# Reordering of the pipelined layer-0 step: the next image's first two skip matmuls and its inverse transform move to the step's end, and the first two norms move earlier

A Trainium2 kernel in raw Bass, reviewed for correctness before it was run.

## The reference

~~~python
import numpy as np
import jax
import jax.numpy as jnp
def _softmax(x, axis=-1):
    return jax.nn.softmax(x, axis=axis)
def _gelu(x):
    return jax.nn.gelu(x, approximate=True)
def _silu(x):
    return jax.nn.silu(x)
def _sigmoid(x):
    return jax.nn.sigmoid(x)
def _layernorm(x, axis=-1, eps=1e-5):
    m = jnp.mean(x, axis=axis, keepdims=True)
    v = jnp.var(x, axis=axis, keepdims=True)
    return (x - m) / jnp.sqrt(v + eps)
def _scatter_add(tgt, idx, src, axis=0):
    return tgt.at[idx].add(src)
def _segment_sum(src, seg, n):
    return jax.ops.segment_sum(src, seg, n)
kernel_name = 'mk_conv_preact_d2_conv_nchw64_95040a'
def setup_inputs(seed: int = 0):
    np.random.seed(seed)
    _w = jnp.asarray
    def _rec_inputs():
        import jax
        import jax.numpy as jnp
        _gk = jax.random.key(seed)
        x = -0.0003929 + 0.9999 * jax.random.normal(jax.random.fold_in(_gk, 1), (16, 64, 128, 128), jnp.float32)
        return x
    x = _rec_inputs()
    def _L0_conv_setup():
        import jax, jax.numpy as jnp
        import numpy as np
        from jax import lax
        B, C, H, W = (16, 64, 128, 128)
        NH = 4
        OPH = C // NH
        MX, MY = (16, 16 // 2 + 1)
        NP1, NP2 = (1000, 500)
        WIN = 3
        HID = 32
        EPS = 1e-05
        def _gelu(x):
            return jax.nn.gelu(x, approximate=False)
        key = jax.random.key(seed)
        ks = jax.random.split(key, 24)
        n = lambda k, s, sc=1.0: jax.random.normal(k, s, jnp.float32) * sc
        return {'x': n(ks[0], (B, C, H, W)), 'se_table': n(ks[1], (NP1, C)), 'se_proj_w': n(ks[2], (C, C), 0.02), 'se_proj_b': jnp.zeros((C,), jnp.float32), 'mhf_wr': n(ks[3], (NH, C, OPH, MX, MY), 0.01), 'mhf_wi': n(ks[4], (NH, C, OPH, MX, MY), 0.01), 'mhf_bias': jnp.zeros((C, 1, 1), jnp.float32), 'sp_table': n(ks[5], (NP2, C)), 'sp_wr': n(ks[6], (C, MX, MY), 0.01), 'sp_wi': n(ks[7], (C, MX, MY), 0.01), 'gate_w1': n(ks[8], (HID, C), 0.05), 'gate_b1': jnp.zeros((HID,), jnp.float32), 'gate_w2': n(ks[9], (3, HID), 0.05), 'gate_b2': jnp.zeros((3,), jnp.float32), 'skip_w': n(ks[10], (C, C), 0.02), 'skip_b': jnp.zeros((C,), jnp.float32), 'mlp_w1': n(ks[11], (2 * C, C), 0.02), 'mlp_b1': jnp.zeros((2 * C,), jnp.float32), 'mlp_w2': n(ks[12], (C, 2 * C), 0.02), 'mlp_b2': jnp.zeros((C,), jnp.float32), 'norm_w': jnp.ones((C,), jnp.float32), 'norm_b': jnp.zeros((C,), jnp.float32)}
    _L0_conv_all = _L0_conv_setup()
    _L0_conv_in = {k: v for k, v in _L0_conv_all.items() if k in ('se_table', 'se_proj_w', 'se_proj_b', 'mhf_wr', 'mhf_wi', 'mhf_bias', 'sp_table', 'sp_wr', 'sp_wi', 'gate_w1', 'gate_b1', 'gate_w2', 'gate_b2', 'skip_w', 'skip_b', 'mlp_w1', 'mlp_b1', 'mlp_w2', 'mlp_b2', 'norm_w', 'norm_b', )}
    del _L0_conv_all
    def _L1_conv_setup():
        import jax, jax.numpy as jnp
        import numpy as np
        EPS = 1e-05
        key = jax.random.key(seed)
        k0, k1 = jax.random.split(key, 2)
        N, C, H, W = (16, 64, 224, 224)
        O, KH = (64, 3)
        x = jax.random.normal(k0, (N, C, H, W), jnp.float32)
        gamma = jnp.ones((C,), jnp.float32)
        beta = jnp.zeros((C,), jnp.float32)
        std = np.sqrt(2.0 / (O * KH * KH)).astype(np.float32)
        weight = jax.random.normal(k1, (O, C, KH, KH), jnp.float32) * std
        alpha = jnp.ones((O, 1, 1, 1), jnp.float32)
        return {'x': x, 'gamma': gamma, 'beta': beta, 'weight': weight, 'alpha': alpha}
    _L1_conv_all = _L1_conv_setup()
    _L1_conv_in = {k: v for k, v in _L1_conv_all.items() if k in ('gamma', 'beta', 'weight', 'alpha', )}
    del _L1_conv_all
    return {
        "x": x,
        "L0_conv_se_table": _L0_conv_in["se_table"],
        "L0_conv_se_proj_w": _L0_conv_in["se_proj_w"],
        "L0_conv_se_proj_b": _L0_conv_in["se_proj_b"],
        "L0_conv_mhf_wr": _L0_conv_in["mhf_wr"],
        "L0_conv_mhf_wi": _L0_conv_in["mhf_wi"],
        "L0_conv_mhf_bias": _L0_conv_in["mhf_bias"],
        "L0_conv_sp_table": _L0_conv_in["sp_table"],
        "L0_conv_sp_wr": _L0_conv_in["sp_wr"],
        "L0_conv_sp_wi": _L0_conv_in["sp_wi"],
        "L0_conv_gate_w1": _L0_conv_in["gate_w1"],
        "L0_conv_gate_b1": _L0_conv_in["gate_b1"],
        "L0_conv_gate_w2": _L0_conv_in["gate_w2"],
        "L0_conv_gate_b2": _L0_conv_in["gate_b2"],
        "L0_conv_skip_w": _L0_conv_in["skip_w"],
        "L0_conv_skip_b": _L0_conv_in["skip_b"],
        "L0_conv_mlp_w1": _L0_conv_in["mlp_w1"],
        "L0_conv_mlp_b1": _L0_conv_in["mlp_b1"],
        "L0_conv_mlp_w2": _L0_conv_in["mlp_w2"],
        "L0_conv_mlp_b2": _L0_conv_in["mlp_b2"],
        "L0_conv_norm_w": _L0_conv_in["norm_w"],
        "L0_conv_norm_b": _L0_conv_in["norm_b"],
        "L1_conv_gamma": _L1_conv_in["gamma"],
        "L1_conv_beta": _L1_conv_in["beta"],
        "L1_conv_weight": _L1_conv_in["weight"],
        "L1_conv_alpha": _L1_conv_in["alpha"],
    }
def reference(x, L0_conv_se_table, L0_conv_se_proj_w, L0_conv_se_proj_b, L0_conv_mhf_wr, L0_conv_mhf_wi, L0_conv_mhf_bias, L0_conv_sp_table, L0_conv_sp_wr, L0_conv_sp_wi, L0_conv_gate_w1, L0_conv_gate_b1, L0_conv_gate_w2, L0_conv_gate_b2, L0_conv_skip_w, L0_conv_skip_b, L0_conv_mlp_w1, L0_conv_mlp_b1, L0_conv_mlp_w2, L0_conv_mlp_b2, L0_conv_norm_w, L0_conv_norm_b, L1_conv_gamma, L1_conv_beta, L1_conv_weight, L1_conv_alpha):
    import jax
    import jax.numpy as jnp
    def _L0_conv_ref(x, se_table, se_proj_w, se_proj_b, mhf_wr, mhf_wi, mhf_bias, sp_table, sp_wr, sp_wi, gate_w1, gate_b1, gate_w2, gate_b2, skip_w, skip_b, mlp_w1, mlp_b1, mlp_w2, mlp_b2, norm_w, norm_b):
        import jax, jax.numpy as jnp
        import numpy as np
        from jax import lax
        B, C, H, W = (16, 64, 128, 128)
        NH = 4
        OPH = C // NH
        MX, MY = (16, 16 // 2 + 1)
        NP1, NP2 = (1000, 500)
        WIN = 3
        HID = 32
        EPS = 1e-05
        def _gelu(x):
            return jax.nn.gelu(x, approximate=False)
        Bc, Cc, Hc, Wc = x.shape
        pooled = lax.reduce_window(x, 0.0, lax.add, (1, 1, WIN, WIN), (1, 1, 1, 1), 'SAME') / float(WIN * WIN)
        hash_vals = jnp.abs(pooled).sum(axis=1)
        idx = jnp.clip((hash_vals * 100.0).astype(jnp.int32) % NP1, 0, NP1 - 1)
        emb = se_table[idx]
        spatial_out = jnp.einsum('bhwc,oc->bohw', emb, se_proj_w) + se_proj_b[None, :, None, None]
        xf = jnp.fft.rfft2(x, axes=(-2, -1), norm='ortho')
        fH, fW = (xf.shape[-2], xf.shape[-1])
        mx, my = (min(MX, fH), min(MY, fW))
        xf_lo = xf[:, :, :mx, :my]
        wt = (mhf_wr + 1j * mhf_wi)[:, :, :, :mx, :my]
        of = jnp.einsum('biXY,hioXY->bhoXY', xf_lo, wt)
        of = of.reshape(Bc, Cc, mx, my)
        freq = jnp.zeros((Bc, Cc, fH, fW), jnp.complex64).at[:, :, :mx, :my].set(of)
        mhf_out = jnp.fft.irfft2(freq, s=(Hc, Wc), axes=(-2, -1), norm='ortho') + mhf_bias[None]
        mag = jnp.abs(xf_lo).mean(axis=(1, 2, 3))
        idx2 = jnp.clip((mag * 1000.0).astype(jnp.int32) % NP2, 0, NP2 - 1)
        mod = sp_table[idx2]
        fw = (sp_wr + 1j * sp_wi)[:, :mx, :my]
        weighted = xf_lo * fw[None] * mod[:, :, None, None]
        freq2 = jnp.zeros((Bc, Cc, fH, fW), jnp.complex64).at[:, :, :mx, :my].set(weighted)
        spectral_out = jnp.fft.irfft2(freq2, s=(Hc, Wc), axes=(-2, -1), norm='ortho')
        g = mhf_out.mean(axis=(2, 3))
        hgate = _gelu(g @ gate_w1.T + gate_b1)
        wts = jax.nn.softmax(hgate @ gate_w2.T + gate_b2, axis=-1)
        a, b, c = (wts[:, i][:, None, None, None] for i in range(3))
        fused = a * spatial_out + b * mhf_out + c * spectral_out
        x_skip = jnp.einsum('bihw,oi->bohw', x, skip_w) + skip_b[None, :, None, None]
        y = fused + x_skip
        mu = y.mean(axis=(1, 2, 3), keepdims=True)
        var = y.var(axis=(1, 2, 3), keepdims=True)
        yn = (y - mu) * lax.rsqrt(var + EPS)
        yn = yn * norm_w[None, :, None, None] + norm_b[None, :, None, None]
        h1 = _gelu(jnp.einsum('bihw,oi->bohw', yn, mlp_w1) + mlp_b1[None, :, None, None])
        h2 = jnp.einsum('bihw,oi->bohw', h1, mlp_w2) + mlp_b2[None, :, None, None]
        return y + h2
    def _L1_conv_ref(x, gamma, beta, weight, alpha):
        import jax, jax.numpy as jnp
        import numpy as np
        EPS = 1e-05
        mean = x.mean(axis=(0, 2, 3), keepdims=True)
        var = x.var(axis=(0, 2, 3), keepdims=True)
        out = (x - mean) * jax.lax.rsqrt(var + EPS)
        out = out * gamma[None, :, None, None] + beta[None, :, None, None]
        a = jnp.where(out >= 0, 1.0, -1.0).astype(x.dtype)
        bw = jnp.where(weight >= 0, 1.0, -1.0) * alpha
        bw = jax.lax.stop_gradient(bw - weight) + weight
        y = jax.lax.conv_general_dilated(a, bw, window_strides=(1, 1), padding=((1, 1), (1, 1)), dimension_numbers=('NCHW', 'OIHW', 'NCHW'))
        return y + x
    def _gn(v, G=32, eps=1e-5):
        B_, C_, H_, W_ = v.shape
        g = v.reshape(B_, G, C_ // G, H_, W_)
        m = jnp.mean(g, axis=(2, 3, 4), keepdims=True)
        s = jnp.var(g, axis=(2, 3, 4), keepdims=True)
        return ((g - m) / jnp.sqrt(s + eps)).reshape(v.shape)
    def _ln_c(v, eps=1e-6):
        m = jnp.mean(v, axis=1, keepdims=True)
        s = jnp.var(v, axis=1, keepdims=True)
        return (v - m) / jnp.sqrt(s + eps)
    def _ln_t(v, eps=1e-5):
        m = jnp.mean(v, axis=-1, keepdims=True)
        s = jnp.var(v, axis=-1, keepdims=True)
        return (v - m) / jnp.sqrt(s + eps)
    def _to_tokens(v):
        B_, C_, H_, W_ = v.shape
        return v.reshape(B_, C_, H_ * W_).transpose(0, 2, 1)
    def _from_tokens(t, like):
        B_, C_, H_, W_ = like.shape
        return t.transpose(0, 2, 1).reshape(B_, C_, H_, W_)
    x = x + _L0_conv_ref(_gn(x), L0_conv_se_table, L0_conv_se_proj_w, L0_conv_se_proj_b, L0_conv_mhf_wr, L0_conv_mhf_wi, L0_conv_mhf_bias, L0_conv_sp_table, L0_conv_sp_wr, L0_conv_sp_wi, L0_conv_gate_w1, L0_conv_gate_b1, L0_conv_gate_w2, L0_conv_gate_b2, L0_conv_skip_w, L0_conv_skip_b, L0_conv_mlp_w1, L0_conv_mlp_b1, L0_conv_mlp_w2, L0_conv_mlp_b2, L0_conv_norm_w, L0_conv_norm_b)
    x = x + _L1_conv_ref(_gn(x), L1_conv_gamma, L1_conv_beta, L1_conv_weight, L1_conv_alpha)
    return x
_drawn_inputs = setup_inputs
def setup_inputs(seed=0):
    import zlib
    import numpy as np
    out = dict(_drawn_inputs(seed))
    spreads = {'L0_conv_se_proj_b': (0.0, 0.307),
     'L0_conv_mhf_bias': (0.0, 0.1),
     'L0_conv_gate_b1': (0.0, 0.32),
     'L0_conv_gate_b2': (0.0, 0.1),
     'L0_conv_skip_b': (0.0, 0.1),
     'L0_conv_mlp_b1': (0.0, 0.1),
     'L0_conv_mlp_b2': (0.0, 0.456),
     'L0_conv_norm_w': (1.0, 0.2),
     'L0_conv_norm_b': (0.0, 0.356),
     'L1_conv_gamma': (1.0, 0.2),
     'L1_conv_beta': (0.0, 0.1),
     'L1_conv_alpha': (1.0, 0.2)}
    factors = {'L0_conv_sp_table': 2.942,
     'L0_conv_sp_wr': 3.601,
     'L0_conv_sp_wi': 3.59,
     'L0_conv_gate_w1': 4.08}
    for name, (base, spread) in spreads.items():
        noise = np.random.default_rng([zlib.crc32(name.encode()), seed]).standard_normal(out[name].shape)
        drawn = base * np.exp(spread * noise) if base else spread * noise
        out[name] = jnp.asarray(drawn.astype(out[name].dtype))
    for name, factor in factors.items():
        out[name] = (out[name] * factor).astype(out[name].dtype)
    return out
~~~

## The kernel before

This version passed the check below.

Parts that the change does not touch are left out, as marked.

~~~python
from contextlib import ExitStack
import concourse.bass as bass
from concourse import mybir
F32 = mybir.dt.float32
BF16 = mybir.dt.bfloat16
I32 = mybir.dt.int32
U32 = mybir.dt.uint32
ALU = mybir.AluOpType
ACT = mybir.ActivationFunctionType
AX = mybir.AxisListType
B, C, H, W = 16, 64, 128, 128
P = 128
PAIRS = H // 2
QUADS = 16
QC = 512
ROWS_Q = H // QUADS
CHUNKS = 4
QPC = QUADS // CHUNKS
MX, MY = 16, 9
MODES = MX * MY
NP1, NP2 = 1000, 500
HID = 2 * C
GH = 32
ENTRY_ROWS = NP1 // 8
EPS = 1e-5
PAD_ROWS = QPC * ROWS_Q + 2
SPEC_K = 2 * MY
RING = 4
EARLY_MLP = 8
EARLY_STATS = 8
MOD_AFTER = 12
PADW = W + 2
LINKS = 170
CONST_COLS = dict(ident=P, band=P, group=P, mean=P, zeros=C, dft_w=32, dft_h=3 * 32,
                  inv_h=2 * P, inv_w=QC, rank=1)
PARAM_COLS = dict(skip=P, up=2 * P, down=C, gate1=GH, gate2=3, gate_b1=1, gate_b2=3,
                  norm_w2=1, down_b2=1, mhf_b=1, mhf_row=C, skip_b=1, fr=MODES, fi=MODES, gamma=1, beta=1, alpha=1)
SETUP_COLS = dict(table=NP1, proj=C, proj_b=C, up_raw=P, norm_b=1, norm_w=1, up_b=1)
CONV_COLS = dict(weight=9 * C, channel=P)
# ... lines 40 to 45 left out
def fused_layers(nc, x_in, consts_in, params_in, setup_in, mhf_in, sp_table_in, conv_in, out):
# ... lines 47 to 51 left out
    with ctx:
        def sb(name, shape, dt=F32):
            return ctx.enter_context(nc.sbuf_tensor(name, shape, dt))
        def pb(name, shape):
            return ctx.enter_context(nc.psum_tensor(name, shape, F32))
        def sem(name):
            return ctx.enter_context(nc.semaphore(name))
        x1_dram = nc.dram_tensor("x1_dram", [B, P, PAIRS * W], F32).ap()
        stats_dram = nc.dram_tensor("stats_dram", [B, P, 2], F32).ap()
        table_dram = nc.dram_tensor("table_dram", [NP1, C], F32).ap()
        waves_dram = nc.dram_tensor("waves_dram", [H, SPEC_K, C], F32).ap()
        rows_dram = nc.dram_tensor("rows_dram", [H, 2 * MY, C], F32).ap()
# ... lines 64 to 115 left out
        def cst(name, rows_=P):
            a, b = const_at[name]
            return consts[0:rows_, a:b]
        def par(name, rows_=P):
            a, b = param_at[name]
            return params[0:rows_, a:b]
# ... lines 122 to 179 left out
        s_inv = sem("s_inv")
        s_rows = sem("s_rows")
        s_rows_out = sem("s_rows_out")
        s_lines = sem("s_lines")
        s_gathered = [sem(f"s_gathered{r}") for r in range(RING)]
        s_scaled = sem("s_scaled")
        s_y_mm = sem("s_y_mm")
        s_y = sem("s_y")
        s_y_stats = sem("s_y_stats")
        s_ln_parts = sem("s_ln_parts")
        s_ln_sums = sem("s_ln_sums")
        s_ln_done = sem("s_ln_done")
        s_up = sem("s_up")
        s_hidden = sem("s_hidden")
        s_down = sem("s_down")
        s_z = sem("s_z")
        s_x1 = sem("s_x1")
        s_x1_stats = sem("s_x1_stats")
        s_mv = sem("s_mv")
        s_mv_out = sem("s_mv_out")
        s_all_stats = sem("s_all_stats")
        s_bn_in = sem("s_bn_in")
        s_bn_sums = sem("s_bn_sums")
        s_bn_var = sem("s_bn_var")
        s_bn_root = sem("s_bn_root")
        s_bn_done = sem("s_bn_done")
        s_x1_in = [sem(f"s_x1_in{k}") for k in range(CHUNKS)]
        s_pre_sign = sem("s_pre_sign")
        s_shortcut = sem("s_shortcut")
        s_signed = sem("s_signed")
        s_shifted = sem("s_shifted")
        s_conv = sem("s_conv")
        s_out = sem("s_out")
        s_out_stored = [sem(f"s_out_stored{k}") for k in range(CHUNKS)]
        s_passed = {e: sem(f"s_passed_{n}") for n, e in (("sync", nc.sync), ("pool", nc.gpsimd), ("pe", nc.tensor),
                                                         ("act", nc.scalar), ("dve", nc.vector))}
        def whole_step():
            up, down, y_, stats = ([(name, q) for q in range(QUADS)] for name in ("up", "down", "y", "stats"))
            later_stats = [("later_stats", q) for q in range(EARLY_STATS)]
            order = [("lines", 0)]
            late_stats = stats[EARLY_STATS:]
            for k in range(EARLY_MLP):
                order += [up[k]] + ([down[k - 1]] if k else [])
                order += {0: late_stats[0:3], 1: late_stats[3:6], 2: late_stats[6:8], 3: [("gn_parts", 0)],
                          4: [("gn_sums", 0)], 5: [("gn_root", 0)], 6: [("gn", 0)]}.get(k, [])
                if k in (3, 6):
                    order += [y_[k // 3 - 1]]
            order += [("norm", 0), ("norm", 1), down[EARLY_MLP - 1]]
            for t in range(QUADS + 4):
                if 2 <= t < QUADS:
                    order += [("norm", t)]
                if 1 <= t <= QUADS:
                    order += [("turn", t - 1)]
                if 2 <= t < QUADS + 2:
                    order += [("dft1", t - 2)]
                if 3 <= t < QUADS + 3:
                    order += [("box", t - 3)]
                if 4 <= t:
                    order += [("hash", t - 4)]
                if t % 4 == 3:
                    order += [y_[2 + t // 4]]
            order += [up[8], ("t2", 0), ("index", 0), y_[7], up[9], down[8], ("dft2", 0), ("magnitude", 0),
                      up[10], down[9], y_[8], *later_stats[0:2], up[11], down[10],
                      ("magnitude_sum", 0), ("mix", 0),
                      ("gate_mean", 0), y_[9], up[12], down[11], ("gate_hidden", 0), y_[10], *later_stats[2:4],
                      ("gate_weights", 0), up[13], down[12], ("coef", 0), y_[11], *later_stats[4:6],
                      up[14], down[13], ("coef_turn", 0), y_[12], up[15], down[14], *later_stats[6:8],
                      y_[13], ("inverse", 0), down[15], ("x1_sum", 0), ("reload", 0), y_[14],
                      y_[15], ("ln", 0)]
            for k in range(CHUNKS):
                order.insert(order.index(y_[4 * k + 3]) + 1, ("load", k))
            for q in range(QUADS):
                at = order.index(y_[q])
                order.insert(min(at + 4, order.index(y_[q + 1])) if q < QUADS - 1 else at + 1, ("y_out", q))
                order.insert(at - 2, ("y_scale", q))
            return order
        OF_PREV = ("up", "down", "x1_sum")
        OF_THIS = ("lines", "y", "y_scale", "y_out", "reload", "ln")
        OF_LATER = ("load", "later_stats")
        def step_order(prev, this, nxt, later):
            order = [t for t in whole_step() if (
                prev if t[0] in OF_PREV else this if t[0] in OF_THIS else later if t[0] in OF_LATER else nxt)]
            if nxt and not this:
                order = [("stats", q) for q in range(EARLY_STATS)] + [t for t in order if t[0] != "load"]
            return order
        class Image:
            def __init__(self, base, k):
                self.n = base * 2 + k
                self.least = 2 + k if not isinstance(base, int) else self.n
                self.side = k % 2
                self.before = base + k // 2
            def at(self, per, c):
                if isinstance(self.n, int):
                    return self.n * per + c
                return self.n * per + max(c, -self.least * per)
        def wait(eng, s, value):
            if not isinstance(value, int) or value > 0:
                eng.wait_ge(s, value)
        def held_wait(eng, s, value):
            wait(eng, s, value)
            if not isinstance(value, int):
                eng.sem_inc(s_passed[eng], 1)
        LOOPS = (B - 4) // 2 - 1
        def steps(eng, run):
            def one(base, n, i=0, k=0):
                images = [Image(base, n + d) if not isinstance(base, int) or 0 <= 2 * base + n + d < B else None
                          for d in range(4)]
                run(step_order(*[m is not None for m in images]), *images, i, k)
            for n in range(-2, 2):
                one(0, n)
            with eng.Fori(1, LOOPS + 1) as i:
                for k in range(2):
                    one(i, k, i, k)
            for n in range(2 * LOOPS + 2, B):
                one(0, n)
        def kept(image):
            return image is not None and isinstance(image.n, int) and image.n >= B - 2
        def source(image):
            return image.n - 2 if not isinstance(image.n, int) or image.n >= 2 else image.n + B - 2
        def conv_steps(eng, run):
            run(None, Image(0, 0))
# ... lines 301 to 308 left out
        CONV_BANKS = 4
# ... lines 310 to 320 left out
        def chunk_cols(k):
            return slice(k * QPC * QC, (k + 1) * QPC * QC)
        def quad_cols(q):
            return slice(q * QC, (q + 1) * QC)
        block = ctx.enter_context(nc.Block())
        @block.sync
        def _(sp):
# ... lines 328 to 331 left out
            def rows_of(t, n_image, parity, j0, n):
                return t[bass.ds(n_image, 1), :, :, :].rearrange(
                    "a c (j t) w -> a t c j w", t=2)[0, parity, :, j0:j0 + n, :]
            def load(image, k):
                held_wait(sp, s_loaded[k], image.at(32, 0))
                for parity in range(2):
                    sp.dma_start(
                        xs[parity * C:(parity + 1) * C, image.side, chunk_cols(k)].rearrange(
                            "p (j w) -> p j w", w=W),
                        rows_of(x_in, image.n, parity, k * 16, 16)).then_inc(s_loaded[k], 16)
            def reload(image, q):
                held_wait(sp, s_x1_stats, image.at(QUADS, q + 1 - RING))
                if kept(image) and (q >= RING or image.n == B - 1):
                    sp.wait_ge(s_x1, image.at(QUADS, q + 1 - RING))
                else:
                    held_wait(sp, s_stored[q % RING], image.at(16 * QUADS // RING, 16 * (q // RING)))
                for parity in range(2):
                    sp.dma_start(
                        x1_ring[parity * C:(parity + 1) * C, q % RING, :].rearrange("p (j w) -> p j w", w=W),
                        rows_of(x_in, image.n, parity, 4 * q, 4)).then_inc(s_reloaded[q % RING], 16)
            def store(image, q):
                held_wait(sp, s_x1, image.at(QUADS, q + 1))
                sp.dma_start(x1_dram[bass.ds(image.n, 1)].rearrange("a p n -> (a p) n")[:, quad_cols(q)],
                             x1_ring[:, q % RING, :]).then_inc(s_stored[q % RING], 16)
# ... lines 356 to 361 left out
            def run(tasks, prev, this, nxt, later, i, k_):
                for name, q in tasks:
# ... lines 364 to 381 left out
                    if name == "x1_sum" and not kept(prev):
                        held_wait(sp, s_mv, prev.at(1, 1))
                        sp.dma_start(stats_dram[bass.ds(prev.n, 1)].rearrange("a p n -> (a p) n"),
                                     mv_out[:, prev.side, :]).then_inc(s_mv_out, 16)
                    if name == "dft1" and q % QPC == QPC - 1:
                        g = q // QPC
                        if g == 0:
                            wait(sp, s_t2, nxt.at(16, 0))
                        sp.wait_ge(s_waves, nxt.at(CHUNKS, g + 1))
                        for t in range(QPC):
# ... lines 392 to 400 left out
                    if name == "inverse":
                        held_wait(sp, s_rows, nxt.at(1, 1))
                        wait(sp, s_lines, nxt.at(64, 0))
                        sp.dma_start(rows_dram.rearrange("h k c -> h (k c)"), rows).then_inc(s_rows_out, 16)
                    if name == "lines":
                        held_wait(sp, s_rows_out, this.at(16, 16))
                        wait(sp, s_y_mm, this.at(QUADS, 0))
                        for j in range(4):
                            src = rows_dram.rearrange("(j r) k c -> j k r c", j=4)[j]
# ... lines 410 to 413 left out
            for r in range(RING):
                sp.wait_ge(s_stored[r], 16 * (B - 2) * QUADS // RING)
            def load_x1(image, k):
                held_wait(sp, s_out_stored[k], image.at(32, -32))
                held_wait(sp, s_x1_in[k], image.at(16, -32))
                sp.dma_start(xs[:, image.side, chunk_cols(k)],
                             x1_dram[bass.ds(source(image), 1)].rearrange("a p n -> (a p) n")[:, chunk_cols(k)]
                             ).then_inc(s_x1_in[k], 16)
            def store_out(image, k):
                held_wait(sp, s_out, image.at(QUADS, (k + 1) * QPC))
                for parity in range(2):
                    sp.dma_start(
                        rows_of(out, source(image), parity, k * 16, 16),
                        xs[parity * C:(parity + 1) * C, image.side, chunk_cols(k)].rearrange(
                            "p (j w) -> p j w", w=W)).then_inc(s_out_stored[k], 16)
            def store_and_load(base, n):
# ... lines 430 to 437 left out
                for n in range(2):
                    store_and_load(i, n)
            for n in range(2):
                for k in range(CHUNKS):
                    store_out(Image((B - 2) // 2, n), k)
            for k in range(CHUNKS):
                sp.wait_ge(s_out_stored[k], 32 * B)
        @block.gpsimd
        def _(pool):
            pool.wait_ge(s_table_out, 16)
            def run(tasks, prev, this, nxt, later, i, k_):
                mine = [t for t in tasks if t[0] == "y"]
                mine[MOD_AFTER:MOD_AFTER] = [t for t in tasks if t[0] == "magnitude_sum"]
                for name, q in mine:
                    if name == "y":
                        slot = q % RING
                        pool.wait_ge(s_index, this.at(1, 1))
                        held_wait(pool, s_y_mm, this.at(QUADS, q - RING + 1))
                        for r in range(ROWS_Q):
                            h = q * ROWS_Q + r
                            pool.indirect_dma_start(
                                out=gathered[:, slot, r, :], out_offset=None, in_=table_dram,
                                in_offset=bass.IndirectOffsetOnAxis(ap=index[:, this.side, h:h + 1], axis=0),
                            ).then_inc(s_gathered[slot], 16)
                    if name == "magnitude_sum":
                        held_wait(pool, s_mod_index, nxt.at(1, 1))
                        pool.indirect_dma_start(
                            out=mod[:, :], out_offset=None,
                            in_=sp_table_in.rearrange("n (c a) -> (n c) a", a=1),
                            in_offset=bass.IndirectOffsetOnAxis(ap=small_u[:, 0:1], axis=0),
                        ).then_inc(s_mod, 16)
            steps(pool, run)
        @block.tensor
        def _(pe):
            pe.wait_ge(s_consts, 64)
            tab = first("table", C)
            for k in range(8):
                last = nc.tensor.matmul(p_turn[0:ENTRY_ROWS, k * C:(k + 1) * C],
                                        tab[:, k * ENTRY_ROWS:(k + 1) * ENTRY_ROWS], first("proj", C),
                                        start=True, stop=True)
            last.then_inc(s_setup_pe, 1)
            a = setup_at["norm_b"][0]
            nc.tensor.matmul(p_misc[:, 0:2], first("up_raw", C), setup[0:C, a:a + 2],
                             start=True, stop=True).then_inc(s_setup_pe, 1)
            pe.wait_ge(s_setup_ready, 1)
            def run(tasks, prev, this, nxt, later, i, k_):
                for name, q in tasks:
                    if name == "up":
                        pe.wait_ge(s_ln_done, prev.at(1, 1))
                        if q == EARLY_MLP and nxt is not None:
                            pe.wait_ge(s_waves, nxt.at(CHUNKS, CHUNKS))
                        for half in range(2):
                            wait(pe, s_hidden, prev.at(2 * QUADS, 2 * q + half - 1))
                            nc.tensor.matmul(p_up[half][:, :], par("up")[:, half * P:(half + 1) * P],
                                             y[:, quad_cols(q)], start=True, stop=True).then_inc(s_up, 1)
                    if name == "down":
                        wait(pe, s_x1, prev.at(QUADS, q - 1 if 0 < q < EARLY_MLP else q))
                        for half in range(2):
                            pe.wait_ge(s_hidden, prev.at(2 * QUADS, 2 * q + half + 1))
                            nc.tensor.matmul(down_bank(q)[half * C:(half + 1) * C, :], par("down"),
                                             hidden[:, q % 2, half, :], start=True, stop=True).then_inc(s_down, 1)
                    if name == "y":
                        out_y = p_y[q % 2]
                        wait(pe, s_y, this.at(QUADS, q - 1))
                        if q == 0:
                            pe.wait_ge(s_lines, this.at(64, 64))
                        nc.tensor.matmul(out_y[:, :], par("skip"), xs[:, this.side, quad_cols(q)],
                                         start=True, stop=False, skip_group_check=True)
                        nc.tensor.matmul(out_y[:, :], lines[:, q, :], cst("inv_w"),
                                         start=False, stop=False, skip_group_check=True)
                        pe.wait_ge(s_scaled, this.at(QUADS, q + 1))
                        for j in range(4):
                            last = nc.tensor.matmul(
                                out_y[:, j * P:(j + 1) * P],
                                gathered[:, q % RING, 2 * j:2 * j + 2, :].rearrange("p r c -> p (r c)"),
                                cst("ident"), start=False, stop=(j == 3), is_transpose=True,
                                skip_group_check=True)
                        last.then_inc(s_y_mm, 1)
                    if name == "ln":
                        pe.wait_ge(s_ln_parts, this.at(1, 1))
                        if prev is not None:
                            pe.wait_ge(s_x1, prev.at(QUADS, QUADS))
                        nc.tensor.matmul(p_down[:, 0:2], cst("mean"), ln[:, 0:2],
                                         start=True, stop=True).then_inc(s_ln_sums, 1)
                    if name == "gn_sums":
                        if this is not None:
                            pe.wait_ge(s_rows, this.at(1, 1))
                        pe.wait_ge(s_gn_parts, nxt.at(1, 1))
                        nc.tensor.matmul(p_misc[:, 0:2], cst("group"), gn[:, nxt.side, 0:2],
                                         start=True, stop=True).then_inc(s_gn_sums, 1)
                    if name == "turn":
                        pe.wait_ge(s_normed, nxt.at(QUADS, q + 1))
                        wait(pe, s_xT, nxt.at(QUADS, q - 1))
                        if q == 0:
                            wait(pe, s_rows, nxt.at(1, 0))
                        if q == 0 and prev is not None:
                            pe.wait_ge(s_x1, prev.at(QUADS, EARLY_MLP))
                        for j in range(4):
                            col = q * QC + j * P
                            last = nc.tensor.transpose(turn_banks[q % 2][:, j * P:(j + 1) * P],
                                                       xs[:, nxt.side, col:col + P], cst("ident"))
                        last.then_inc(s_turned, 1)
                    if name == "box":
                        pe.wait_ge(s_hbox, nxt.at(QUADS, q + 1))
                        wait(pe, s_hashed, nxt.at(QUADS, q - 1))
                        nc.tensor.matmul(box_banks[q % 2][:, :], cst("band"), hbox[:, q % 2, :],
                                         start=True, stop=True).then_inc(s_boxed, 1)
                    if name == "dft1":
                        pe.wait_ge(s_xT, nxt.at(QUADS, q + 1))
                        wait(pe, s_waves, nxt.at(CHUNKS, q // QPC - 1))
                        if q % QPC == 0 and q < 2 * QPC and prev is not None:
                            pe.wait_ge(s_hidden, prev.at(2 * QUADS, 2 * EARLY_MLP))
                        t = q % QPC
                        nc.tensor.matmul(p_up[q // QPC % 2][32 * t:32 * (t + 1), :], cst("dft_w"),
                                         ring_quad(q), start=True, stop=True).then_inc(s_dft1, 1)
                    if name == "dft2":
                        pe.wait_ge(s_hashed, nxt.at(QUADS, QUADS))
                        pe.wait_ge(s_t2, nxt.at(16, 16))
                        for ky in range(MY):
                            for half in range(2):
                                for part in range(2):
                                    m = cst("dft_h")[:, (half + part) * 32:(half + part + 1) * 32]
                                    last = nc.tensor.matmul(
                                        p_misc[half * C:(half + 1) * C, ky * 32:(ky + 1) * 32],
                                        t2[:, part * MY + ky, :], m, start=(part == 0), stop=(part == 1))
                        last.then_inc(s_dft2, 1)
                    if name == "mix":
                        pe.wait_ge(s_spec, nxt.at(1, 1))
                        for ky in range(MY):
                            for kx in range(MX):
                                m = ky * MX + kx
                                last = nc.tensor.matmul(mixed(ky), spec_pad[:, m * 32:(m + 1) * 32],
                                                        mhf_w[:, m, :], start=(kx == 0), stop=(kx == MX - 1))
                        last.then_inc(s_mixed, 1)
                    if name == "magnitude_sum":
                        held_wait(pe, s_magsum_in, nxt.at(1, 1))
                        nc.tensor.matmul(p_misc[0:C, 0:1], cst("mean", C)[:, 0:C], sm[0:C, 0:1],
                                         start=True, stop=True).then_inc(s_magsum, 1)
                    if name == "gate_mean":
                        held_wait(pe, s_gate_row, nxt.at(1, 1))
                        nc.tensor.matmul(p_misc[0:C, 8:9], mean_row[:, :], cst("ident", 1)[:, 0:1],
                                         start=True, stop=True).then_inc(s_gate_mean, 1)
                    if name == "gate_hidden":
                        held_wait(pe, s_gate_in, nxt.at(1, 1))
                        nc.tensor.matmul(p_misc[0:GH, 0:1], par("gate1", C), sm[0:C, 8:9],
                                         start=True, stop=True).then_inc(s_gate1, 1)
                    if name == "gate_weights":
                        pe.wait_ge(s_gate_hb, nxt.at(1, 1))
                        nc.tensor.matmul(p_misc[:, 4:7], gate_hb[:, :], par("gate2", GH),
                                         start=True, stop=True).then_inc(s_gate2, 1)
                    if name == "coef_turn":
                        held_wait(pe, s_coef, nxt.at(1, 1))
# ... lines 590 to 606 left out
            nc.tensor.matmul(p_box[:, 2 * B:4 * B], cst("group"), conv_st,
                             start=True, stop=True).then_inc(s_bn_sums, 1)
            banks = [p_y[0], p_y[1], p_up[0], p_up[1]]
            def conv(this, nxt):
                if this is None:
                    return
                for q in range(QUADS):
                    pe.wait_ge(s_signed, this.at(QUADS, q + 1))
                    pe.wait_ge(s_shifted, this.at(CHUNKS, min((4 * q + 4) // 16 + 1, CHUNKS)))
                    wait(pe, s_out, this.at(QUADS, q + 1 - CONV_BANKS))
                    for t in range(2):
                        for kw in range(3):
# ... lines 619 to 625 left out
        def _(act):
            act.wait_ge(s_table_out, 16)
            def run(tasks, prev, this, nxt, later, i, k_):
                for name, q in tasks:
                    if name == "up":
# ... lines 631 to 633 left out
                        for half in range(2):
                            act.wait_ge(s_up, prev.at(2 * QUADS, 2 * q + half + 1))
                            wait(act, s_down, prev.at(2 * QUADS, 2 * (q - 2) + half + 1))
                            nc.scalar.activation(hidden[:, q % 2, half, :], p_up[half][:, :], ACT.Gelu,
                                                 bias=fold[:, 3:4], scale=fold[:, 2:3]).then_inc(s_hidden, 1)
                    if name == "y_scale":
# ... lines 640 to 643 left out
                        rows_q = gathered[:, q % RING, :, :].rearrange("p r c -> p (r c)")
                        nc.scalar.mul(rows_q, rows_q, weights[:, this.side, 0:1]).then_inc(s_scaled, 1)
                    if name == "y_out":
                        act.wait_ge(s_y_mm, this.at(QUADS, q + 1))
                        wait(act, s_z, this.at(QUADS, q + 1 - QUADS))
                        nc.scalar.copy(y[:, quad_cols(q)], p_y[q % 2][:, :]).then_inc(s_y, 1)
                    if name == "ln":
                        act.wait_ge(s_ln_var, this.at(1, 1))
                        nc.scalar.sqrt(ln[:, 3:4], ln[:, 2:3]).then_inc(s_ln_root, 1)
                    if name == "gn_root":
                        act.wait_ge(s_gn_var, nxt.at(1, 1))
                        nc.scalar.sqrt(gn[:, nxt.side, 3:4], gn[:, nxt.side, 2:3]).then_inc(s_gn_root, 1)
                    if name == "magnitude":
                        act.wait_ge(s_mag2, nxt.at(1, 1))
# ... lines 658 to 663 left out
                    if name == "turn":
                        act.wait_ge(s_turned, nxt.at(QUADS, q + 1))
                        if q == 0 and prev is not None:
                            act.wait_ge(s_down, prev.at(2 * QUADS, 2 * EARLY_MLP))
                        wait(act, s_hbox, nxt.at(QUADS, q - 2))
                        wait(act, s_dft1, nxt.at(QUADS, q - 3))
                        bank = turn_banks[q % 2]
                        if q % QPC == QPC - 1:
# ... lines 672 to 677 left out
                    if name == "dft1" and q % QPC == QPC - 1:
                        g = q // QPC
                        act.wait_ge(s_dft1, nxt.at(QUADS, q + 1))
                        if g == 0:
                            wait(act, s_rows_out, nxt.at(16, 0))
                        wait(act, s_waves_out[g % 2], nxt.at(128, g // 2 * 64))
                        nc.scalar.copy(waves[:, g % 2, :], p_up[g % 2][:, :]).then_inc(s_waves, 1)
                    if name == "dft2":
# ... lines 686 to 688 left out
                    if name == "gate_hidden":
                        act.wait_ge(s_gate1, nxt.at(1, 1))
                        nc.scalar.activation(gate_h[:, :], p_misc[0:GH, 0:1], ACT.Gelu,
                                             bias=par("gate_b1", GH)).then_inc(s_gate_h, 1)
                    if name == "gate_weights":
                        act.wait_ge(s_logits, nxt.at(1, 1))
                        nc.scalar.activation(sm[:, 24:27], sm[:, 20:23], ACT.Exp,
                                             accum_out=sm[:, 27:28]).then_inc(s_exp, 1)
                    if name == "inverse":
                        act.wait_ge(s_inv, nxt.at(1, 1))
                        for part, bank in enumerate((p_turn, p_box)):
                            at = part * MY * C
                            nc.scalar.copy(rows[:, at:at + QC], bank[:, :])
                            last = nc.scalar.copy(rows[:, at + QC:at + MY * C],
                                                  p_misc[:, part * C:(part + 1) * C])
                        last.then_inc(s_rows, 1)
            steps(act, run)
            act.wait_ge(s_bn_var, 1)
# ... lines 707 to 710 left out
            def affine(this, nxt):
                if nxt is None:
                    return
                for q in range(QUADS):
                    wait(act, s_x1_in[q // QPC], nxt.at(16, -16))
                    held_wait(act, s_signed, nxt.at(QUADS, q - 1))
                    cols = xs[:, nxt.side, quad_cols(q)]
# ... lines 718 to 725 left out
        def _(dve):
            base, count = [0], [0]
            def link(ins, held=False):
                count[0] += 1
                ins.then_inc(s_order, 1)
                (held_wait if held else wait)(dve, s_order, base[0] + count[0])
            v = nc.vector
            dve.wait_ge(s_consts, 64)
# ... lines 734 to 770 left out
            def run(tasks, prev, this, nxt, later, i, k_):
# ... lines 772 to 775 left out
                for name, q in tasks:
# ... lines 777 to 792 left out
                    if name == "x1_sum":
                        dve.wait_ge(s_x1_stats, prev.at(QUADS, QUADS))
                        held_wait(dve, s_mv_out, prev.at(16, -16))
                        v.bn_aggr(mv_out[:, prev.side, :], bn6[:, 0, :, :]).then_inc(s_mv, 1)
                        dve.wait_ge(s_mv, prev.at(1, 1))
                    if name == "y_out" and q or name == "ln":
                        done = q - 1 if name == "y_out" else QUADS - 1
                        dve.wait_ge(s_y, this.at(QUADS, done + 1))
                        v.bn_stats(bn6[:, 1, done, :], y[:, quad_cols(done)]).then_inc(s_y_stats, 1)
                    if name == "ln":
                        held_wait(dve, s_y_stats, this.at(QUADS, QUADS))
# ... lines 804 to 810 left out
                        link(v.tensor_tensor(sm[:, 41:42], sm[:, 39:40], sm[:, 40:41], ALU.subtract))
                        v.tensor_scalar(ln[:, 2:3], sm[:, 41:42], EPS, None, ALU.add).then_inc(s_ln_var, 1)
                        dve.wait_ge(s_ln_root, this.at(1, 1))
                        dve.wait_ge(s_ln_var, this.at(1, 1))
                        refine_root(ln[:, 3:4], ln[:, 2:3], sm[:, 42:43])
                        wait(dve, s_hidden, this.at(2 * QUADS, 0))
                        link(v.reciprocal(fold[:, 2:3], ln[:, 3:4]))
                        link(v.tensor_tensor(sm[:, 42:43], fold[:, 2:3], sm[:, 38:39], ALU.mult))
# ... lines 819 to 821 left out
                    if name in ("stats", "later_stats"):
                        image = nxt if name == "stats" else later
                        dve.wait_ge(s_loaded[q // QPC], image.at(32, 32))
                        v.bn_stats(bn6[:, 2, q, :], xs[:, image.side, quad_cols(q)]).then_inc(s_gn_stats, 1)
                    if name in ("gn_parts", "gn_root", "gn"):
                        g = gn[:, nxt.side, :]
# ... lines 828 to 846 left out
                    if name == "box":
                        dve.wait_ge(s_xT, nxt.at(QUADS, min(q + 2, QUADS)))
                        wait(dve, s_boxed, nxt.at(QUADS, q - 1))
                        link(v.tensor_tensor(hbox[:, q % 2, :], ring_quad(q, -1), ring_quad(q), ALU.add))
                        v.tensor_tensor(hbox[:, q % 2, :], hbox[:, q % 2, :], ring_quad(q, 1),
                                        ALU.add).then_inc(s_hbox, 1)
                    if name == "hash":
                        dve.wait_ge(s_boxed, nxt.at(QUADS, q + 1))
                        v.tensor_reduce(hash_v[:, q * ROWS_Q:(q + 1) * ROWS_Q],
                                        box_banks[q % 2][:, :].rearrange("p (r c) -> p r c", c=C), AX.X, ALU.add,
                                        apply_absolute_value=True).then_inc(s_hashed, 1)
                    if name == "index":
                        dve.wait_ge(s_hashed, nxt.at(QUADS, QUADS))
                        wait(dve, s_y_mm, nxt.at(QUADS, -QUADS))
                        value = hash_v[:, :]
                        link(v.tensor_scalar(value, value, 1.0 / 9.0, 100.0, ALU.mult, ALU.mult))
                        floor_mod(value, hash_i[:, :], hash_f[:, 0, :], hash_f[:, 1, :], NP1)
                        v.tensor_copy(index[:, nxt.side, :], value).then_inc(s_index, 1)
                    if name == "magnitude":
                        dve.wait_ge(s_spec, nxt.at(1, 1))
# ... lines 867 to 996 left out
            def sign_and_out(this, nxt):
                for q in range(QUADS):
                    if nxt is not None:
                        dve.wait_ge(s_pre_sign, nxt.at(QUADS, q + 1))
                        wait(dve, s_conv, nxt.at(QUADS, -QUADS))
                        v.tensor_scalar(signs[:, nxt.side, 0, 4 * q:4 * q + 4, 1:W + 1],
                                        pre_sign[:, q % 2, :].rearrange("p (j w) -> p j w", w=W),
# ... lines 1004 to 1048 left out
def laid_out(inputs):
# ... lines 1050 to 1073 left out
    put("gate_b2", np.tile(a["L0_conv_gate_b2"], (P, 1)))
# ... lines 1075 to 1081 left out
    put("proj_b", np.tile(a["L0_conv_se_proj_b"], (P, 1)))
# ... lines 1083 to 1091 left out
def kernel(**inputs):
# ... lines 1093 to 1102 left out
    args = [nc.dram_tensor(k, v.shape, mb.dt.from_np(v.dtype), kind="ExternalInput").ap()
            for k, v in arrays.items()]
    args.append(nc.dram_tensor("out_0", (B, C, H, W), F32, kind="ExternalOutput").ap())
# ... lines 1106 to 1109 left out
~~~

## The change

The change fills TensorE's idle time around the layer norm that closes each step. The skip matmuls of the next image's quads 0 and 1 open their two `p_y` accumulations at the end of the step, with the inverse transform between them. In the following step `y` 0 and `y` 1 only add the `lines` product and the transposes. The first two `norm` tasks are issued before the last early MLP quad so that the turn loop can start sooner.

~~~diff
--- before.py
+++ after.py
@@ -223,9 +223,11 @@
                 order += {0: late_stats[0:3], 1: late_stats[3:6], 2: late_stats[6:8], 3: [("gn_parts", 0)],
                           4: [("gn_sums", 0)], 5: [("gn_root", 0)], 6: [("gn", 0)]}.get(k, [])
                 if k in (3, 6):
                     order += [y_[k // 3 - 1]]
-            order += [("norm", 0), ("norm", 1), down[EARLY_MLP - 1]]
+                if k == EARLY_MLP - 2:
+                    order += [("norm", 0), ("norm", 1)]
+            order += [down[EARLY_MLP - 1]]
             for t in range(QUADS + 4):
                 if 2 <= t < QUADS:
                     order += [("norm", t)]
                 if 1 <= t <= QUADS:
@@ -243,10 +245,10 @@
                       ("magnitude_sum", 0), ("mix", 0),
                       ("gate_mean", 0), y_[9], up[12], down[11], ("gate_hidden", 0), y_[10], *later_stats[2:4],
                       ("gate_weights", 0), up[13], down[12], ("coef", 0), y_[11], *later_stats[4:6],
                       up[14], down[13], ("coef_turn", 0), y_[12], up[15], down[14], *later_stats[6:8],
-                      y_[13], ("inverse", 0), down[15], ("x1_sum", 0), ("reload", 0), y_[14],
-                      y_[15], ("ln", 0)]
+                      y_[13], down[15], ("x1_sum", 0), ("reload", 0), y_[14],
+                      y_[15], ("skip", 0), ("inverse", 0), ("skip", 1), ("ln", 0)]
             for k in range(CHUNKS):
                 order.insert(order.index(y_[4 * k + 3]) + 1, ("load", k))
             for q in range(QUADS):
                 at = order.index(y_[q])
@@ -479,8 +481,11 @@
             a = setup_at["norm_b"][0]
             nc.tensor.matmul(p_misc[:, 0:2], first("up_raw", C), setup[0:C, a:a + 2],
                              start=True, stop=True).then_inc(s_setup_pe, 1)
             pe.wait_ge(s_setup_ready, 1)
+            def skip(image, q):
+                nc.tensor.matmul(p_y[q % 2][:, :], par("skip"), xs[:, image.side, quad_cols(q)],
+                                 start=True, stop=False, skip_group_check=True)
             def run(tasks, prev, this, nxt, later, i, k_):
                 for name, q in tasks:
                     if name == "up":
                         pe.wait_ge(s_ln_done, prev.at(1, 1))
@@ -490,20 +495,27 @@
                             wait(pe, s_hidden, prev.at(2 * QUADS, 2 * q + half - 1))
                             nc.tensor.matmul(p_up[half][:, :], par("up")[:, half * P:(half + 1) * P],
                                              y[:, quad_cols(q)], start=True, stop=True).then_inc(s_up, 1)
                     if name == "down":
+                        if q == 1 and this is not None:
+                            pe.wait_ge(s_rows, this.at(1, 1))
                         wait(pe, s_x1, prev.at(QUADS, q - 1 if 0 < q < EARLY_MLP else q))
                         for half in range(2):
                             pe.wait_ge(s_hidden, prev.at(2 * QUADS, 2 * q + half + 1))
                             nc.tensor.matmul(down_bank(q)[half * C:(half + 1) * C, :], par("down"),
                                              hidden[:, q % 2, half, :], start=True, stop=True).then_inc(s_down, 1)
+                    if name == "skip":
+                        if this is not None:
+                            pe.wait_ge(s_y, this.at(QUADS, QUADS - 1 + q))
+                        skip(nxt, q)
                     if name == "y":
                         out_y = p_y[q % 2]
-                        wait(pe, s_y, this.at(QUADS, q - 1))
+                        if q >= 2:
+                            pe.wait_ge(s_y, this.at(QUADS, q - 1))
                         if q == 0:
                             pe.wait_ge(s_lines, this.at(64, 64))
-                        nc.tensor.matmul(out_y[:, :], par("skip"), xs[:, this.side, quad_cols(q)],
-                                         start=True, stop=False, skip_group_check=True)
+                        if q >= 2:
+                            skip(this, q)
                         nc.tensor.matmul(out_y[:, :], lines[:, q, :], cst("inv_w"),
                                          start=False, stop=False, skip_group_check=True)
                         pe.wait_ge(s_scaled, this.at(QUADS, q + 1))
                         for j in range(4):
~~~

## The check

The check is the build for the chip, then a run in the instruction-level simulator with its race detector on. The run must end, and the outputs must be finite and agree with the reference within bounds. The ways it can end:

A. it passes
B. a data race: two accesses to the same memory (SBUF, PSUM or DRAM) that nothing orders, a PSUM bank conflict among them
C. a semaphore race: a wait that different increments can meet, or an increment or clear that is not ordered with a wait and can change what the wait sees
D. deadlock or hang: instructions wait on each other for ever, whether the build finds the cycle, the simulator stops, or the run times out
E. NaN or inf turns up in an output or on the way
F. wrong values: finite, but they differ from the reference by more than the check allows
G. a read of memory that was never written or still holds another tile's data, or an access out of bounds
H. the build refuses the kernel: no space, an operand or instruction that the hardware rules do not allow, or a check of the builder such as low-precision accumulation
I. the chip stops the program with an error

## The review, before the run

**`p_y` banks, the riskiest move.** `skip(nxt, q)` opens bank `q % 2` with `start=True` a step before `y` 0 and `y` 1 add to it.
- The old wait was `wait(pe, s_y, this.at(QUADS, q - 1))`. For image m it asked for 16m-1 at q=0 and 16m at q=1.
- The new wait is `pe.wait_ge(s_y, this.at(QUADS, QUADS - 1 + q))` on image m-1, which gives 16(m-1)+15 and 16(m-1)+16. These are the same numbers.
- Quad 14 sits in `p_y[0]` and quad 15 in `p_y[1]`. Counts 15 and 16 are therefore exactly the `y_out` copies that free each bank.
- Between the skips and `y` 0 and `y` 1, PE runs inverse, ln, up, down and `gn_sums`. In the visible code these name `p_down`, `p_up`, `p_misc` and `down_bank`.
- `turn`, `box`, `mix` and late `down` already interleave with open `y` groups, so their banks cannot be `p_y`. No other `start=True` clears the pending bits, and the order of the sum is unchanged.

**Every `y` 0/1 has its skip.** Steps run from -2 to 15, and each image is `nxt` exactly one step before it is `this`. Step -2 opens image 0 with no wait because `this` is None. Step 13 opens image 15, and step 14 has no `nxt`, so no group is left open before conv takes `p_y`. Sides agree: `nxt` at offset k+2 becomes `this` at the same offset in the next step.

**`xs` read by the early skip.** PE has already waited on `s_normed` for all 16 quads in `turn`. The load running in that step targets `later.side`, which equals `this.side`, the other half. The kept images 14 and 15 are written back only when they are `prev`, after their `y`.

**Inverse banks against the next step.** ACT reads `p_turn`, `p_box` and `p_misc` after `y_out` 15 and before the ln `sqrt`.
- `down` 1 now has `pe.wait_ge(s_rows, this.at(1, 1))`, `gn_sums` already had one, and `turn` 0 waits too.
- `down_bank(0)` is not shown. However, every `up` waits on `s_ln_done`. That depends on `s_ln_root`, which ACT issues after the inverse copies. Down 0 is covered whichever bank it uses.

**`rows`, `rows_dram`, `lines`.** SP still sends `rows` after `s_rows`. It overwrites `rows_dram` only after `wait(sp, s_lines, nxt.at(64, 0))`, and `lines` waits for `s_rows_out`. ACT's `wait(act, s_rows_out, nxt.at(16, 0))` at `dft1` precedes the next write of `rows`. The latency is more exposed but the order holds.

**Deadlock, by engine at the step's tail.**
- PE: y14, y15, skip 0, inverse, skip 1, ln.
- ACT: `y_scale` 14, `y_out` 13, `y_scale` 15, `y_out` 14, `y_out` 15, inverse, sqrt.
- SP: x1_sum, reload, load 3, inverse.
- Skip 0 needs `y_out` 14, and skip 1 needs `y_out` 15, which ACT runs before it waits on `s_inv`.
- `y_out` 15 needs `s_z` of prev quad 15; up 15 is issued before y14.
- The insertion arithmetic puts `y_out` 13 just before y14 and `y_scale` 14 before reload. Both depend only on earlier work.

**Earlier `norm`.** `norm` 0 and 1 follow `gn` and `y` 1 at k=6. In step -2 `gn` and `norm` were already adjacent, so the norm code relies on no intervening task. ACT's up 7 now queues behind them, but `gn` needs only down 5 and earlier. No cycle forms.

**Semaphores and counts.** No increment is added or removed. `s_y` and `s_rows` each have one producer engine. The DVE `link` count against `LINKS` does not change, because DVE gains no instruction. The new PE waits have the same plain form as the waits before `mix` and `turn`.

**Least trust.** The moved inverse deserves the least. Its PE operands are in lines not shown, and DVE's down 15, x1_sum and ln work may now overlap it. The visible DVE tail writes `mv_out`, `bn6`, `ln`, `sm` and `fold`, none of which is a likely operand of the inverse.

Chances: A 83%, B 7%, C 1%, D 3%, E 1%, F 2%, G 1%, H 1%, I 1%.
Forecast: A

## The result

The version passed the check.

## Which parts matter

Each of these was run through the same check:

- the change without its part at lines 494 to 494 (from `wait(pe, s_x1, prev.at(QUADS, q - 1 if 0 < q < EARLY_MLP else q))`) of the kernel before: passed the check
- the change without its part at lines 499 to 505 (from `if name == "y":`) of the kernel before: passed the check

## Why

**The early `skip` and the `p_y` banks.** On PE, the tail of the step is y 14, y 15, skip 0, inverse, skip 1, ln. `skip(nxt, q)` opens bank `p_y[q % 2]` with `start=True`. Before that, PE waits on `pe.wait_ge(s_y, this.at(QUADS, QUADS - 1 + q))`.

For image m these counts are 16m+15 and 16m+16. They are reached by the `y_out` copies of quad 14, which empties `p_y[0]`, and of quad 15, which empties `p_y[1]`. The wait deleted from `y` 0 and 1 of image m+1 asked for the same two numbers. Quads 2 to 15 keep their wait, now written `pe.wait_ge(s_y, this.at(QUADS, q - 1))`.

A count one lower would let skip 0 write `p_y[0]` while `y_out` 14 may still be reading it. With skip 1 ahead of y 15 in PE's order and the same wait, PE would wait for a copy of a result that it has yet to produce. Neither was run.

**The group stays open into the next step.** The other PE tasks shown name `p_up`, `p_down`, `p_misc`, `down_bank`, `turn_banks`, `box_banks` and `mixed`. In the kernel before, each `y` group opened and closed inside one PE task. Tasks using the last four ran between such tasks with no wait of their own on `s_y` in the code shown, which is evidence that their banks are not `p_y`; the definitions are not shown. `y` 0 then adds `lines` with `start=False`, as it always did.

Each image is `nxt` exactly once before it is `this`. Step -2 opens image 0 and step 13 opens image 15.

**The run without lines 499 to 505.** Leaving this part out removes PE's `skip` branch and restores the skip matmul inside `y`. The `skip` tasks are then ignored by PE. It passed, so the inverse move and the norm move hold without the early skip. The full version shows that they hold with it.

**The inverse banks.** The move puts ACT's reads of `p_turn`, `p_box` and `p_misc` close to the next step's first writes. `turn` 0 waits on `s_rows` through `wait(pe, s_rows, nxt.at(1, 0))`, and `gn_sums` waits through `pe.wait_ge(s_rows, this.at(1, 1))`. Both lines are older than the change.

The new `pe.wait_ge(s_rows, this.at(1, 1))` at down 1 is the part at line 494. The version without it passed, so this check does not need it.

A chain explains that for any bank, visible except for the increment of `s_ln_done`, which is among the lines left out:
- ACT runs the inverse copies before the `ln` sqrt that raises `s_ln_root`.
- DVE waits for `s_ln_root` before it refines the root and writes `fold`.
- PE's `up` waits on `pe.wait_ge(s_ln_done, prev.at(1, 1))` before any `down`.

If `inverse` were placed after `ln`, that chain would no longer cover the copies (not run).

**`rows` and `lines`.** SP sends `rows` after `held_wait(sp, s_rows, nxt.at(1, 1))`. It reads `rows_dram` back in the next step after `held_wait(sp, s_rows_out, this.at(16, 16))`. `y` 0 waits on `pe.wait_ge(s_lines, this.at(64, 64))`. All three counts go with the image, so a later inverse costs only time.

**The earlier `norm`.** `norm` 0 and 1 still follow `gn` in the list, and `turn` still waits on `s_normed`. In step -2 the up, down and `y` tasks are filtered out, so `gn` and `norm` were already adjacent there.

**Not settled.** `down_bank`, PE's inverse block and the `norm` handler are among the lines left out. The run without the wait therefore does not say whether the chain or a bank that `inverse` never uses makes it spare. No run left out the norm move or the inverse move, and no run shows time saved.

## On a chip

The two skip groups now stay open across the step boundary, and the transposes still join them with `start=False`. The Trainium skill's "PSUM — Partial Sum Buffer" page says only TensorE changes the `has_written` bits and that an fp32 transpose set them. It does not state that an fp32 transpose accumulates, so that part, which the kernel had before the change as well, rests on the simulator alone, and nothing shown is a chip run.

## The review in hindsight

The forecast of a pass was right. The deciding step was working the `s_y` counts out with numbers: the deleted wait and the new one ask for the same two values, 15 and 16 past the earlier image's base. The second good step was following `s_ln_done` back through `s_ln_root` to ACT's order, so that `down` was covered whichever bank it uses. The run without the new `s_rows` wait agrees with that argument.

The review applied the chain only to down 0 and listed the new wait as what protects down 1. The same chain covers every `down` in the step, so the review could have called that wait spare.

Two statements are not borne out by the lines shown. The first is that `turn`, `box`, `mix` and late `down` "already interleave with open `y` groups": in the kernel before, PE opened and closed each group inside one `y` task, so those tasks came between groups, before a wait for the copy out and not inside an open group. The second is "ACT's up 7 now queues behind them". The `norm` handler is among the lines left out, so which engine runs it cannot be read. The conclusion that no cycle forms did not depend on it.

## What to carry to other kernels

When the opening matmul of an accumulation is moved ahead of its group, check at least these things: that its operands are already written at the new place, that its wait asks for the count at which the bank's last reader finishes, that no write from outside the group reaches that bank before the group closes, and that every group opened is also closed at the ends of the loop. Count both the old wait and the new one with real numbers. A wait added in such a change may be spare: follow the waits already there through each engine's program order before calling it the guard, and note which reordering would make it necessary.
